# A change to a kernel

A Trainium2 kernel in raw Bass. Each change is traced through the code before it is run; then its result is given, and at the end why.

## The inputs

The reference program's inputs, by name, type and shape:

~~~text
L0_attn_u: float32 [8, 512, 256]
L0_attn_W_in: float32 [256, 1156]
L0_attn_conv_w: float32 [640, 4]
L0_attn_conv_b: float32 [640]
L0_attn_dt_bias: float32 [4]
L0_attn_A_log: float32 [4]
L0_attn_D: float32 [4]
L0_attn_norm_w: float32 [512]
L0_attn_W_out: float32 [512, 256]
L0_ffn_router_w: float32 [16, 256]
L0_ffn_w_gate: float32 [16, 256, 176]
L0_ffn_w_up: float32 [16, 256, 176]
L0_ffn_w_down: float32 [16, 176, 256]
L0_ffn_sh_gate: float32 [256, 704]
L0_ffn_sh_up: float32 [256, 704]
L0_ffn_sh_down: float32 [704, 256]
L0_ffn_sh_gate_w: float32 [256, 1]
~~~

## The kernel

This version passes the check below. Parts that the changes do not touch are left out, as marked.

~~~python
import numpy as np
import concourse.bass as bass
from concourse import mybir
from contextlib import ExitStack
BATCH, SEQ, D_MODEL = 8, 512, 256
TOKENS = BATCH * SEQ
HEADS, HEAD_DIM, STATE = 4, 128, 64
D_INNER = HEADS * HEAD_DIM
TAPS = 4
EXPERTS, TOP_K, I_MOE, I_SHARED = 16, 4, 176, 704
LN_EPS = 1e-5
P = 128
KD = D_MODEL // P
CHUNK = 128
QS = SEQ // CHUNK
# ... lines 16 to 18 left out
XBC_TILES = (D_INNER + 2 * STATE) // P
# ... lines 20 to 28 left out
def sandwich_kernel(nc, u, w_in, w_out, small_d,
# ... lines 30 to 34 left out
    def sem(name):
        if name not in sems:
            sems[name] = whole.enter_context(nc.semaphore(name))
        return sems[name]
# ... lines 39 to 42 left out
    with whole:
        x1_dram = nc.dram_tensor("x1_scratch", (TILES, P, D_MODEL), F32, kind="Internal").ap()
        def alloc(stack, name, shape, dt=F32):
            return stack.enter_context(nc.sbuf_tensor(name, shape, dt))
# ... lines 47 to 52 left out
        with ExitStack() as st:
            win_hi = alloc(st, "win_hi", [P, KD, W_IN_COLS], F32R)
            win_lo = alloc(st, "win_lo", [P, KD, W_IN_COLS], F32R)
            wo_hi = alloc(st, "wo_hi", [P, HEADS, D_MODEL], F32R)
# ... lines 57 to 63 stand in the diff
            after = XBC_TILES * TAPS
            conv_bias = small[:, after:after + XBC_TILES]
            after += XBC_TILES
            norm_col, dtb_row, alog_row, d_row = (
# ... lines 68 to 74 stand in the diff
            dt_rows = alloc(st, "dt_rows", [HEADS, SEQ])
            dt_y = alloc(st, "dt_y", [P, QS * HEADS])
            dt_neg = alloc(st, "dt_neg", [P, QS * HEADS])
            dt_nabs = alloc(st, "dt_nabs", [P, QS * HEADS])
            dt_e = alloc(st, "dt_e", [P, QS * HEADS])
# ... lines 80 to 108 stand in the diff
            xn2 = alloc(st, "xn2", [P, D_MODEL])
            st1 = alloc(st, "st1", [P, 6]); mv1 = alloc(st, "mv1", [P, 2])
# ... lines 111 to 117 left out
            wo_scaled = gate_z[1][:].rearrange("p a b -> p (a b)")[:, HEADS * D_MODEL:2 * HEADS * D_MODEL].rearrange(
                "p (k n) -> p k n", k=HEADS)
            def bank(name, dt=F32):
                return st.enter_context(nc.psum_tensor(name, [P, 512], dt))
            pa = [bank("pa0"), bank("pa1")]
# ... lines 123 to 149 stand in the diff
                        b = p * 2 + par
                        for s in ORDER:
# ... lines 152 to 171 stand in the diff
                    sp.dma_start(win_raw, w_in.rearrange("(k p) n -> p k n", p=P)).then_inc(sem("win_loaded"), 16)
                    def x_load(b):
                        sp.wait_ge(sem("x_normed"), b)
                        sp.dma_start(x_in[:], u_tiles(b)).then_inc(sem("x_loaded"), 16)
# ... lines 176 to 182 left out
                    for dst, src in consts:
                        sp.dma_start(dst, src).then_inc(sem("consts_loaded"), 16)
                    sp.dma_start(wo_raw, w_out.rearrange("(h p) n -> p h n", p=P)).then_inc(sem("wo_loaded"), 16)
# ... lines 186 to 188 left out
                    def v(b, par, q):
                        j = b * QS + q
                        sp.wait_ge(sem(f"x1_done{q % 2}"), b * 2 + q // 2)
                        sp.dma_start(x_res[q % 2][:], tile_of(x_tiles, j)).then_inc(sem(f"res_loaded{q % 2}"), 16)
                    def r(b, par, q):
                        j = b * QS + q
                        sp.wait_ge(sem(f"x1_done{q % 2}"), b * 2 + q // 2 + 1)
                        sp.dma_start(tile_of(x1_dram, j), x1[q % 2][:]).then_inc(sem(f"x1_stored{q % 2}"), 16)
                    def la(b):
# ... lines 198 to 201 left out
                    for i in range(2):
                        sp.wait_ge(sem(f"x1_stored{i}"), 16 * TILES // 2)
                @block.gpsimd
                def _(pool):
                    nc.gpsimd.memset(exponent[:], -0.5)
                    nc.gpsimd.memset(ones[:], 1.0).then_inc(sem("pool_consts"), 1)
                    pool.wait_ge(sem("pool_consts"), 1)
                    def la(b):
                        pool.wait_ge(sem("ve0_done"), b + 1)
# ... lines 211 to 235 stand in the diff
                    def r(b, par, q):
                        pool.wait_ge(sem("ve2_done"), b * QS + q + 1)
                        nc.gpsimd.tensor_tensor(rs2[:], ve2[:], exponent[:, 0:1], ALU.pow).then_inc(sem("rs2_done"), 1)
                    walk({**nothing, "la": la, "a": a, "b": bb, "v": v, "r": r}, pool.Fori)
                @block.scalar
                def _(act):
                    act.wait_ge(sem("consts_loaded"), 16 * 5)
                    act.wait_ge(sem("win_loaded"), 16)
                    nc.scalar.activation(win_hi[:], win_raw, ACT.Copy).then_inc(sem("win_hi_done"), 1)
                    nc.scalar.activation(rw_hi[:], rw_raw[:], ACT.Copy).then_inc(sem("rw_hi_done"), 1)
                    nc.scalar.activation(aneg_row[:], alog_row, ACT.Exp).then_inc(sem("a_exp"), 1)
# ... lines 247 to 251 left out
                    nc.scalar.activation(wo_hi[:], wo_scaled, ACT.Copy).then_inc(sem("wo_hi_done"), 1)
                    def lc(b):
# ... lines 254 to 276 stand in the diff
                            if kind == "dt":
                                if not (isinstance(b, int) and b == 0):
                                    act.wait_ge(sem("dtt_filled"), b)
                                nc.scalar.activation(dt_rows[:], src[0:HEADS, :], ACT.Copy).then_inc(free, 1)
# ... lines 281 to 313 stand in the diff
                        act.wait_ge(sem("xt_tok_filled"), j + 1)
                        act.wait_ge(sem("y_filled"), before(b, q))
                        act.wait_ge(sem("xw_done"), b * 3 + (0, 0, 1, 2)[q])
                        for h in range(HEADS):
                            last = nc.scalar.activation(xs[c][:, h, :], p_xt[:, h * P:(h + 1) * P], ACT.Copy, scale=dt[par][:, q * HEADS + h:q * HEADS + h + 1])
                        last.then_inc(sem("xs_done"), 1)
                        act.wait_ge(sem("seg_filled"), j + 1)
# ... lines 321 to 334 stand in the diff
                        act.wait_ge(sem("t2_filled"), j + 1)
                        nc.scalar.activation(xt_hi[:, :, bass.ds(j * P, P)], pa[1][:, 0:KD * P].rearrange("p (k n) -> p k n", k=KD), ACT.Copy).then_inc(sem("t2_hi_done"), 1)
                    walk({**nothing, "lc": lc, "s": s, "p": p, "a": a, "b": bb, "t": t}, act.Fori)
                @block.vector
                def _(dve):
# ... lines 340 to 342 left out
                    def setup():
                        dve.wait_ge(sem("win_hi_done"), 1)
                        nc.vector.tensor_tensor(win_lo[:], win_raw, f32(win_hi[:]), ALU.subtract).then_inc(sem("win_lo_done"), 1)
# ... lines 346 to 348 left out
                        nc.vector.tensor_scalar(aneg_row[:], aneg_row[:], -1.0, None, ALU.mult).then_inc(sem("a_neg"), 1)
                        dve.wait_ge(sem("wo_hi_done"), 1)
                        nc.vector.tensor_tensor(wo_lo[:], wo_scaled, f32(wo_hi[:]), ALU.subtract).then_inc(sem("wo_lo_done"), 1)
                    def la(b):
# ... lines 353 to 362 left out
                        nc.vector.tensor_scalar(ve0[:].unsqueeze(2), mv0[:, :, 1:2], LN_EPS, None, ALU.add).then_inc(sem("ve0_done"), 1)
                    def lb(b):
# ... lines 365 to 369 left out
                    def lc(b):
                        for k in range(KD):
                            dve.wait_ge(sem("xt_hi_done"), b * 2 + k + 1)
                            part = bass.ds(b * SEQ, SEQ)
# ... lines 374 to 390 stand in the diff
                        nc.vector.tensor_scalar(dt_neg[:], dt_y[:], -1.0, None, ALU.mult).then_inc(sem("dt_neg_done"), 1)
                        dve.wait_ge(sem("dt_neg_done"), b + 1)
                        nc.vector.tensor_tensor(dt_nabs[:], dt_y[:], dt_neg[:], ALU.min).then_inc(sem("dt_nabs_done"), 1)
                    def p(b, par):
                        dve.wait_ge(sem("dt_l_done"), b + 1)
                        nc.vector.scalar_tensor_tensor(dt[par][:], dt_y[:], 0.0, dt_l[:], ALU.max, ALU.add).then_inc(sem("dt_done"), 1)
                        dve.wait_ge(sem("dt_done"), b + 1)
                        nc.vector.tensor_tensor(a_dt[par][:].rearrange("p (q h) -> p q h", h=HEADS), dt[par][:].rearrange("p (q h) -> p q h", h=HEADS), aneg_row[:].unsqueeze(1).to_broadcast([P, QS, HEADS]), ALU.mult).then_inc(sem("a_dt_done"), 1)
                    def a(b, par, q):
                        j, c = b * QS + q, q % 2
                        dve.wait_ge(sem("misc_filled"), j + 1)
                        nc.vector.tensor_tensor(cb[c][:], p_misc[:, CB], causal[:], ALU.mult).then_inc(sem("cb_done"), 1)
                        dve.wait_ge(sem("cb_done"), j + 1)
                        dve.wait_ge(sem("decay_done"), j + 1)
                        dve.wait_ge(sem("y_filled"), before(b, q))
                        nc.vector.tensor_tensor(mix[c][:], decay[c][:], cb[c][:].unsqueeze(1).to_broadcast([P, HEADS, P]), ALU.mult).then_inc(sem("mix_done"), 1)
                    def bb(b, par, q):
                        j, c = b * QS + q, q % 2
                        dve.wait_ge(sem("y_filled"), j + 1)
                        if q < QS - 1:
# ... lines 411 to 423 stand in the diff
                        nc.vector.tensor_tensor(yg[:], y_sum[:], gate_z[par][:, :, q * P:(q + 1) * P], ALU.mult).then_inc(sem("yg_done"), 1)
                    def v(b, par, q):
                        j = b * QS + q
                        dve.wait_ge(sem("v_filled"), j + 1)
                        nc.vector.bn_stats(st1[:], pa[0][:, 0:D_MODEL]).then_inc(sem("st1_done"), 1)
                        nc.vector.tensor_scalar(sse[:], pa[0][:, D_MODEL:D_MODEL + 1], 1.0 / D_INNER, LN_EPS, ALU.mult, ALU.add).then_inc(sem("sse_done"), 1)
# ... lines 430 to 434 left out
                        nc.vector.scalar_tensor_tensor(ve1[:], sse[:], LN_EPS, mv1[:, 1:2], ALU.mult, ALU.add).then_inc(sem("ve1_done"), 1)
                    def r(b, par, q):
                        j, c = b * QS + q, q % 2
                        dve.wait_ge(sem("rs1_done"), j + 1)
                        nc.vector.tensor_scalar(shifted[:], pa[0][:, 0:D_MODEL], mv1[:, 0:1], rs1[:], ALU.subtract, ALU.mult).then_inc(sem("pa0_free"), 1)
# ... lines 440 to 442 left out
                        nc.vector.tensor_tensor(x1[c][:], x_res[c][:], shifted[:], ALU.add).then_inc(sem(f"x1_done{c}"), 1)
# ... lines 444 to 449 left out
                        nc.vector.tensor_scalar(ve2[:], mv2[:, 1:2], LN_EPS, None, ALU.add).then_inc(sem("ve2_done"), 1)
                    def n(b, par, q):
# ... lines 452 to 454 left out
                        nc.vector.tensor_scalar(xn2[:], x1[c][:], mv2[:, 0:1], rs2[:], ALU.subtract, ALU.mult).then_inc(sem("xn2_done"), 1)
                    def t(b, par, q):
# ... lines 457 to 459 left out
                        nc.vector.tensor_tensor(xt_lo[:, :, part], pa[1][:, 0:KD * P].rearrange("p (k n) -> p k n", k=KD), f32(xt_hi[:, :, part]), ALU.subtract).then_inc(sem("pa1_free"), 1)
                    walk({**nothing, "la": la, "lb": lb, "lc": lc, "s": s, "p": p, "a": a, "b": bb, "v": v, "r": r, "n": n, "t": t}, dve.Fori)
                @block.tensor
                def _(pe):
# ... lines 464 to 469 left out
                    def lc(b):
                        pe.wait_ge(sem("x_normed"), b + 1)
                        for k in range(KD):
                            pe.wait_ge(sem(f"pa{k}_free"), use_l(b, k) - 1)
# ... lines 474 to 483 stand in the diff
                            elif kind == "z":
                                c0, w = m * P, P
                            else:
                                c0, w = D_INNER + m * P, P
                            for k in range(KD):
                                part = bass.ds(b * SEQ, SEQ)
# ... lines 490 to 495 stand in the diff
                        hold(pe)
                        for q in range(QS):
                            last = nc.tensor.transpose(p_misc[:, 192 + q * HEADS:192 + (q + 1) * HEADS], dt_rows[:, q * P:(q + 1) * P], ident[0:HEADS, 0:HEADS])
                        last.then_inc(sem("dtt_filled"), 1)
                    def a(b, par, q):
                        j, c = b * QS + q, q % 2
                        ts = slice(q * P, (q + 1) * P)
                        if q == 0:
                            if not (isinstance(b, int) and b == BATCH - 1):
                                pe.wait_ge(sem("dt_y_done"), b + 2)
                            pe.wait_ge(sem("silu_done"), (b + 1) * XBC_TILES)
                            pe.wait_ge(sem("a_dt_done"), b + 1)
# ... lines 508 to 516 stand in the diff
                            last = nc.tensor.transpose(p_xt[:, h * P:(h + 1) * P], xbc[par][:, h, ts], ident[:])
                        last.then_inc(sem("xt_tok_filled"), 1)
                        pe.wait_ge(sem("am_done"), j + 1)
# ... lines 520 to 528 stand in the diff
                        pe.wait_ge(sem("xs_done"), j + 1)
                        pe.wait_ge(sem("mix_done"), j + 1)
                        pe.wait_ge(sem("y_sum_done"), j)
                        if q:
                            pe.wait_ge(sem("ce_c_done"), b * 3 + q)
                            pe.wait_ge(sem("state_done"), b * 3 + q)
# ... lines 535 to 556 stand in the diff
                    def t(b, par, q):
# ... lines 558 to 564 left out
        with ExitStack() as st:
# ... lines 566 to 569 left out
            with ExitStack() as rt:
                logit_rows = [alloc(rt, f"logit_rows{i}", [GATES, SEQ]) for i in range(2)]
                logits = alloc(rt, "logits", [P, TILES, GATES])
                index = alloc(rt, "index", [P, EXPERTS])
# ... lines 574 to 596 left out
                with nc.Block() as block:
                    @block.sync
                    def _(sp):
                        for dst, src in ((index[:], index_d), (spread[:], spread_d.bitcast(BF16))):
                            sp.dma_start(dst, src).then_inc(sem("router_consts"), 16)
# ... lines 602 to 832 left out
            with ExitStack() as fi:
# ... lines 834 to 842 left out
                with nc.Block() as block:
# ... lines 844 to 850 left out
                    def _(act):
# ... lines 852 to 855 left out
                        for i in range(2):
                            act.wait_ge(sem(f"out_stored{i}"), 16 * (BATCH // 2))
# ... lines 858 to 864 left out
                    def _(dve):
                        with dve.Fori(0, BATCH // 2) as p:
                            for i in range(2):
# ... lines 868 to 876 left out
                                nc.vector.tensor_scalar(vef[i][:].unsqueeze(2), mvf[i][:, :, 1:2], LN_EPS, None, ALU.add).then_inc(sem(f"vef_done{i}"), 1)
                            for i in range(2):
# ... lines 879 to 885 left out
                                nc.vector.tensor_tensor(final[i][:], normed[i][:], x1_in[i][:], ALU.add).then_inc(sem(f"final_done{i}"), 1)
_SHAPE_CONSTS = ("ident", "causal", "later", "index", "spread")
def _layout(inputs):
# ... lines 889 to 894 left out
    ups = [np.concatenate([r, s], axis=1).reshape(KD, P, CHUNKS, P) for r, s in zip(routed, shared)]
    down = np.concatenate([of("ffn_w_down").reshape(wide, D_MODEL),
                           np.pad(of("ffn_sh_down"), ((0, pad), (0, 0)))]).reshape(CHUNKS, P, D_MODEL)
    moe = np.concatenate([np.transpose(w, (2, 1, 0, 3)).reshape(CHUNKS, P, KD * P) for w in ups] + [down], axis=2)
# ... lines 899 to 906 stand in the diff
    spread = (np.tile(one, (PARTS, 1)).view(np.uint32) >> 16).astype(np.uint16).reshape(PARTS * GATES, CHUNKS, P)
    index = np.tile(np.arange(EXPERTS, dtype=np.float32), (P, 1))
    small = np.concatenate(
        [np.transpose(of("attn_conv_w").reshape(XBC_TILES, P, TAPS), (1, 0, 2)).reshape(P, -1),
         of("attn_conv_b").reshape(XBC_TILES, P).T, of("attn_norm_w").reshape(HEADS, P).T]
        + [np.tile(of("attn_" + n), (P, 1)) for n in ("dt_bias", "A_log", "D")], axis=1)
    return {**{"attn_" + n: of("attn_" + n) for n in ("u", "W_in", "W_out")}, "small": small, "gates": gates, "moe": moe,
            "ident": np.eye(P, dtype=np.float32), "causal": causal, "later": later, "index": index, "spread": spread}
def kernel(**inputs):
# ... lines 916 to 919 left out
    for name, a in _layout(inputs).items():
        a = np.ascontiguousarray(a)
        arrays[f"in_{name}"] = a
        args.append(nc.dram_tensor(f"in_{name}", a.shape, mybir.dt.from_np(a.dtype), kind="ExternalInput").ap())
    args.append(nc.dram_tensor("out_0", (BATCH, SEQ, D_MODEL), mybir.dt.float32, kind="ExternalOutput").ap())
# ... lines 925 to 927 left out
~~~

## The check

Each version is built for the chip and then run in the instruction-level simulator with its race detector on. The run must end, and the outputs must be finite and agree with the reference within bounds. A version can fail by a data race, a semaphore race, a deadlock, NaN or inf, wrong values, a read of memory that it has not written, or a refusal by the build. The simulator fills memory that was never written with NaN and refuses most reads of bytes that still belong to an earlier tile.

## Change 1, to the kernel above

~~~diff
--- before.py
+++ after.py
@@ -57,7 +57,7 @@
             wo_lo = alloc(st, "wo_lo", [P, HEADS, D_MODEL], F32R)
             rw_raw = alloc(st, "rw_raw", [P, KD, GATES])
             causal = alloc(st, "causal", [P, P])
-            later = alloc(st, "later", [P, P + STATE])
+            later = alloc(st, "later", [P, P])
             ones = alloc(st, "ones", [P, P])
             small = alloc(st, "small", [P, XBC_TILES * (TAPS + 1) + 4 * HEADS])
             conv_taps = small[:, 0:XBC_TILES * TAPS].rearrange("p (m k) -> p m k", k=TAPS)
@@ -68,7 +68,7 @@
                 small[:, after + i * HEADS:after + (i + 1) * HEADS] for i in range(4))
             aneg_row = alloc(st, "aneg_row", [P, HEADS])
             xbc = [alloc(st, f"xbc{i}", [P, XBC_TILES, SEQ]) for i in range(2)]
-            c_act = [alloc(st, f"c_act{i}", [STATE, SEQ]) for i in range(2)]
+            c_act = [alloc(st, f"c_act{i}", [P, SEQ]) for i in range(2)]
             gate_z = [alloc(st, f"gate_z{i}", [P, HEADS, SEQ]) for i in range(2)]
             conv_in = [alloc(st, f"conv_in{i}", [P, TAPS - 1 + SEQ]) for i in range(2)]
             conv_acc = [alloc(st, f"conv_acc{i}", [P, SEQ]) for i in range(2)]
@@ -80,29 +80,32 @@
             dt_l = alloc(st, "dt_l", [P, QS * HEADS])
             dt = [alloc(st, f"dt{i}", [P, QS * HEADS]) for i in range(2)]
             a_dt = [alloc(st, f"a_dt{i}", [P, QS * HEADS]) for i in range(2)]
-            carry = [alloc(st, f"carry{i}", [STATE, QS * HEADS]) for i in range(2)]
+            carry = [alloc(st, f"carry{i}", [P, QS * 2]) for i in range(2)]
             x_in = alloc(st, "x_in", [P, QS, D_MODEL])
             x_norm = alloc(st, "x_norm", [P, QS, D_MODEL])
             st0 = alloc(st, "st0", [P, QS, 6])
             mv0 = alloc(st, "mv0", [P, QS, 2])
             ve0 = alloc(st, "ve0", [P, QS])
             rs0 = alloc(st, "rs0", [P, QS])
-            am = [alloc(st, f"am{i}", [P, HEADS, P + STATE]) for i in range(2)]
+            am = [alloc(st, f"am{i}", [P, HEADS, P]) for i in range(2)]
+            am_all = [alloc(st, f"am_all{i}", [P, 2, 2, STATE]) for i in range(2)]
             decay = [alloc(st, f"decay{i}", [P, HEADS, P]) for i in range(2)]
             mix = [alloc(st, f"mix{i}", [P, HEADS, P]) for i in range(2)]
             xs = [alloc(st, f"xs{i}", [P, HEADS, P]) for i in range(2)]
             xw = alloc(st, "xw", [P, HEADS, P])
             cb = [alloc(st, f"cb{i}", [P, P]) for i in range(2)]
-            ce = [alloc(st, f"ce{i}", [STATE, HEADS, P]) for i in range(2)]
-            ce_c = [alloc(st, f"ce_c{i}", [STATE, HEADS, P]) for i in range(2)]
+            ce = [alloc(st, f"ce{i}", [P, 2, P]) for i in range(2)]
             b_tok = [alloc(st, f"b_tok{i}", [P, STATE]) for i in range(2)]
-            state = alloc(st, "state", [STATE, HEADS, P])
-            state_dec = alloc(st, "state_dec", [STATE, HEADS, P])
+            state = alloc(st, "state", [P, 2, P])
+            state_dec = alloc(st, "state_dec", [P, 2, P])
+            xd = [alloc(st, f"xd{i}", [P, HEADS, P]) for i in range(2)]
             y_sum = alloc(st, "y_sum", [P, HEADS, P])
             yg = alloc(st, "yg", [P, HEADS, P])
             yg_hi = [alloc(st, f"yg_hi{i}", [P, HEADS, P], F32R) for i in range(2)]
             yg_lo = [alloc(st, f"yg_lo{i}", [P, HEADS, P], F32R) for i in range(2)]
             ysq = alloc(st, "ysq", [P, HEADS, P])
+            sq_pair = alloc(st, "sq_pair", [P, 2, P])
+            sq_sum = [alloc(st, f"sq_sum{i}", [P, P]) for i in range(2)]
             x_res = [alloc(st, f"x_res{i}", [P, D_MODEL]) for i in range(2)]
             shifted = alloc(st, "shifted", [P, D_MODEL])
             x1 = [alloc(st, f"x1_{i}", [P, D_MODEL]) for i in range(2)]
@@ -123,27 +126,35 @@
             p_seg, p_cum, p_y, p_state, p_xt, p_misc = (
                 bank(n) for n in ("p_seg", "p_cum", "p_y", "p_state", "p_xt", "p_misc"))
             CB, BT = slice(0, P), slice(P, P + STATE)
-            DTT, TOT = slice(192, 192 + QS * HEADS), slice(224, 224 + QS * HEADS)
-            ORDER = ["s", "p", "a0", "a1", "b0", "v0", "a2", "r0", "b1", "n0", "v1", "a3", "r1", "t0",
-                     "b2", "n1", "v2", "b3", "la", "r2", "t1", "n2", "lb", "lc", "v3", "r3", "t2",
-                     "n3", "t3"]
+            DTT = slice(192, 192 + QS * HEADS)
+            ORDER = ["s0", "a0", "a1", "b0", "p", "a2", "b1", "v0", "a3", "r0", "b2", "n0", "v1",
+                     "la", "r1", "t0", "b3", "lb", "n1", "v2", "r2", "t1", "lc", "n2", "v3", "t2",
+                     "r3", "s1", "n3", "t3"]
+            def late(b, first):
+                return isinstance(b, int) and b >= first
+            def base(b):
+                return b * 10 + 7 - late(b, BATCH - 1)
             def use_s(b, n):
-                return n // 2 + 3 if isinstance(b, int) and b == 0 else b * 10 - 2 + n // 2
-            def after_s(b):
-                return 76 if isinstance(b, int) and b == BATCH - 1 else b * 10 + 12
+                if isinstance(b, int) and b == 0:
+                    return n // 2 + 3
+                if n < NT // 2:
+                    return b * 10 - 2 + n // 2
+                return b * 10 - 3 - late(b, BATCH - 1) + (6 + (n - 3) // 2 if n % 2 else 8 + (n - 4) // 2)
             def use_v(b, q):
-                return after_s(b) + q + 1 + (q == 3 and not (isinstance(b, int) and b >= BATCH - 2))
+                return base(b) + q + 1 + 3 * (not late(b, BATCH - 1)) + (q == 3 and not late(b, BATCH - 2))
             def use_t(b, q):
-                return after_s(b) + q + 1 + (q >= 2 and not (isinstance(b, int) and b >= BATCH - 2))
+                return (base(b) + q + 1 + 2 * (not late(b, BATCH - 1)) + (q >= 2 and not late(b, BATCH - 2))
+                        + 3 * (q == 3 and not late(b, BATCH - 1)))
             def use_l(b, k):
-                return b + 1 if isinstance(b, int) and b < 2 else b * 10 - 4 - k
+                return b + 1 if isinstance(b, int) and b < 2 else b * 10 - 6 - 2 * k
             def before(b, q):
                 return b * QS + max(q - 1, 0)
             def walk(stages, loop):
                 for b in range(2):
                     for s in ("la", "lb", "lc"):
                         stages[s](b)
-                stages["s"](0, 0)
+                stages["s"](0, 0, 0)
+                stages["s"](0, 0, 1)
                 stages["p"](0, 0)
                 def pair(p, last):
                     for par in range(2):
@@ -152,20 +163,22 @@
                             if s[0] == "l":
                                 if not last:
                                     stages[s](b + 2)
-                            elif s in "sp":
+                            elif s[0] in "sp":
                                 if not (last and par == 1):
-                                    stages[s](b + 1, 1 - par)
+                                    stages[s[0]](b + 1, 1 - par, *map(int, s[1:]))
                             else:
                                 stages[s[0]](b, par, int(s[1]))
                 with loop(0, BATCH // 2 - 1) as p:
                     pair(p, False)
                 pair(BATCH // 2 - 1, True)
             nothing = {s: (lambda *a: None) for s in ("la", "lb", "lc", "s", "p", "a", "b", "v", "r", "n", "t")}
-            TILE_ORDER = [("dt", 0)]
+            CONV_ORDER = [HEADS, *range(HEADS)]
+            TILE_ORDER = [("dt", 0), ("x", HEADS)]
             for m in range(HEADS):
-                TILE_ORDER += [("z", m), ("x", m)]
-            TILE_ORDER.append(("x", HEADS))
+                TILE_ORDER += [("x", m), ("z", m)]
             NT = len(TILE_ORDER)
+            def tiles(half):
+                return list(enumerate(TILE_ORDER))[half * NT // 2:(half + 1) * NT // 2]
             with nc.Block() as block:
                 @block.sync
                 def _(sp):
@@ -211,25 +224,31 @@
                         nc.gpsimd.tensor_tensor(rs0[:], ve0[:], exponent[:], ALU.pow).then_inc(sem("rs0_done"), 1)
                     def a(b, par, q):
                         j, c = b * QS + q, q % 2
-                        if q:
-                            pool.wait_ge(sem("ce_done"), j + 1)
-                            pool.wait_ge(sem("y_filled"), before(b, q))
-                            nc.gpsimd.tensor_tensor(ce_c[c][:], ce[c][:], c_act[par][:, q * P:(q + 1) * P].unsqueeze(1).to_broadcast([STATE, HEADS, P]), ALU.mult).then_inc(sem("ce_c_done"), 1)
                         if q < QS - 1:
                             pool.wait_ge(sem("xs_done"), j + 1)
                             pool.wait_ge(sem("decay_done"), j + 1)
                             pool.wait_ge(sem("state_filled"), b * 3 + q)
                             nc.gpsimd.tensor_tensor(xw[:], xs[c][:], decay[c][:, :, P - 1:P].to_broadcast([P, HEADS, P]), ALU.mult).then_inc(sem("xw_done"), 1)
+                        if q:
+                            pool.wait_ge(sem("ce_done"), j + 1)
+                            nc.gpsimd.tensor_tensor(ce[c][:], ce[c][:], c_act[par][:, q * P:(q + 1) * P].unsqueeze(1).to_broadcast([P, 2, P]), ALU.mult).then_inc(sem("ce_c_done"), 1)
+                        pool.wait_ge(sem("silu_done"), (b + 1) * XBC_TILES)
+                        pool.wait_ge(sem("y_sum_done"), before(b, q))
+                        nc.gpsimd.tensor_tensor(xd[c][:], xbc[par][:, 0:HEADS, q * P:(q + 1) * P], d_row.unsqueeze(2).to_broadcast([P, HEADS, P]), ALU.mult).then_inc(sem("xd_done"), 1)
                     def bb(b, par, q):
                         j, c = b * QS + q, q % 2
                         if 0 < q < QS - 1:
                             pool.wait_ge(sem("state_done"), b * 3 + q)
                             pool.wait_ge(sem("carry_done"), b + 1)
-                            nc.gpsimd.tensor_tensor(state_dec[:], state[:], carry[par][:, q * HEADS:(q + 1) * HEADS].unsqueeze(2).to_broadcast([STATE, HEADS, P]), ALU.mult).then_inc(sem("state_dec_done"), 1)
+                            nc.gpsimd.tensor_tensor(state_dec[:], state[:], carry[par][:, q * 2:(q + 1) * 2].unsqueeze(2).to_broadcast([P, 2, P]), ALU.mult).then_inc(sem("state_dec_done"), 1)
                         pool.wait_ge(sem("yg_hi_done"), j + 1)
                         pool.wait_ge(sem("yg_done"), j + 1)
                         pool.wait_ge(sem("v_filled"), before(b, q))
                         nc.gpsimd.tensor_tensor(yg_lo[c][:], yg[:], f32(yg_hi[c][:]), ALU.subtract).then_inc(sem("yg_lo_done"), 1)
+                        pool.wait_ge(sem("ysq_done"), j + 1)
+                        nc.gpsimd.tensor_tensor(sq_pair[:], ysq[:, 0:2, :], ysq[:, 2:4, :], ALU.add).then_inc(sem("sq_pair_done"), 1)
+                        pool.wait_ge(sem("sq_pair_done"), j + 1)
+                        nc.gpsimd.tensor_tensor(sq_sum[c][:], sq_pair[:, 0, :], sq_pair[:, 1, :], ALU.add).then_inc(sem("sq_sum_done"), 1)
                     def v(b, par, q):
                         pool.wait_ge(sem("ve1_done"), b * QS + q + 1)
                         nc.gpsimd.tensor_tensor(rs1[:], ve1[:], exponent[:, 0:1], ALU.pow).then_inc(sem("rs1_done"), 1)
@@ -254,23 +273,25 @@
                         for k in range(KD):
                             act.wait_ge(sem("xt_filled"), b * 2 + k + 1)
                             nc.scalar.activation(xt_hi[:, k, bass.ds(b * SEQ, SEQ)], pa[k][:], ACT.Copy).then_inc(sem("xt_hi_done"), 1)
-                    def s(b, par):
-                        waiting = []
-                        def silu(m):
-                            act.wait_ge(sem("conv_done"), b * XBC_TILES + m + 1)
-                            src = conv_acc[m % 2]
-                            if m < HEADS:
-                                nc.scalar.activation(xbc[par][:, m, :], src[:], ACT.Silu).then_inc(sem("silu_done"), 1)
+                    def silu(b, par, o):
+                        m = CONV_ORDER[o]
+                        act.wait_ge(sem("conv_done"), b * XBC_TILES + o + 1)
+                        src = conv_acc[o % 2]
+                        if m < HEADS:
+                            nc.scalar.activation(xbc[par][:, m, :], src[:], ACT.Silu).then_inc(sem("silu_done"), 1)
+                        else:
+                            nc.scalar.activation(xbc[par][0:STATE, m, :], src[0:STATE, :], ACT.Silu)
+                            nc.scalar.activation(c_act[par][0:STATE, :], src[STATE:P, :], ACT.Silu)
+                            nc.scalar.activation(c_act[par][STATE:P, :], src[STATE:P, :], ACT.Silu).then_inc(sem("silu_done"), 1)
+                    def s(b, par, half):
+                        if half == 0:
+                            if not isinstance(b, int) or b > 1:
+                                act.wait_ge(sem("y_filled"), (b - 1) * QS)
+                                act.wait_ge(sem("yg_done"), (b - 1) * QS)
                             else:
-                                nc.scalar.activation(xbc[par][0:STATE, m, :], src[0:STATE, :], ACT.Silu)
-                                nc.scalar.activation(c_act[par][:], src[STATE:P, :], ACT.Silu).then_inc(sem("silu_done"), 1)
-                        if not isinstance(b, int) or b > 1:
-                            act.wait_ge(sem("y_filled"), (b - 1) * QS)
-                            act.wait_ge(sem("yg_done"), (b - 1) * QS)
-                        else:
-                            act.wait_ge(sem("wo_lo_done"), 1)
-                            act.wait_ge(sem("win_lo_done"), 1)
-                        for n, (kind, m) in enumerate(TILE_ORDER):
+                                act.wait_ge(sem("wo_lo_done"), 1)
+                                act.wait_ge(sem("win_lo_done"), 1)
+                        for n, (kind, m) in tiles(half):
                             act.wait_ge(sem("proj_filled"), b * NT + n + 1)
                             src = pa[n % 2]
                             free = sem(f"pa{n % 2}_free")
@@ -281,33 +302,37 @@
                             elif kind == "z":
                                 nc.scalar.activation(gate_z[par][:, m, :], src[:], ACT.Silu).then_inc(free, 1)
                             else:
-                                act.wait_ge(sem("conv_done"), b * XBC_TILES + max(m - 1, 0))
-                                if isinstance(b, int) and b == 0 and m < 2:
+                                o = CONV_ORDER.index(m)
+                                act.wait_ge(sem("conv_done"), b * XBC_TILES + max(o - 1, 0))
+                                if isinstance(b, int) and b == 0 and o == 0:
                                     act.wait_ge(sem("pads_zero"), 1)
-                                nc.scalar.activation(conv_in[m % 2][:, TAPS - 1:], src[:], ACT.Copy).then_inc(sem("conv_in_done"), 1)
-                                act.wait_ge(sem("silu_done"), b * XBC_TILES + max(m - 1, 0))
-                                nc.scalar.activation(conv_acc[m % 2][:], src[:], ACT.Identity, bias=conv_bias[:, m:m + 1], scale=conv_taps[:, m, TAPS - 1:TAPS]).then_inc(free, 1)
-                                waiting.append(m)
-                                if len(waiting) > 1:
-                                    silu(waiting.pop(0))
-                        for m in waiting:
-                            silu(m)
+                                nc.scalar.activation(conv_in[o % 2][:, TAPS - 1:], src[:], ACT.Copy).then_inc(sem("conv_in_done"), 1)
+                                act.wait_ge(sem("silu_done"), b * XBC_TILES + max(o - 1, 0))
+                                nc.scalar.activation(conv_acc[o % 2][:], src[:], ACT.Identity, bias=conv_bias[:, m:m + 1], scale=conv_taps[:, m, TAPS - 1:TAPS]).then_inc(free, 1)
+                                if o:
+                                    silu(b, par, o - 1)
+                        if half:
+                            silu(b, par, XBC_TILES - 1)
                     def p(b, par):
+                        if isinstance(b, int) and b == 0:
+                            nc.scalar.preload_act_table_set("natural_log_exp_and_others")
                         act.wait_ge(sem("dt_nabs_done"), b + 1)
                         nc.scalar.activation(dt_e[:], dt_nabs[:], ACT.Exp).then_inc(sem("dt_e_done"), 1)
                         act.wait_ge(sem("dt_e_done"), b + 1)
                         nc.scalar.activation(dt_l[:], dt_e[:], ACT.Ln, bias=1.0).then_inc(sem("dt_l_done"), 1)
                     def a(b, par, q):
                         j, c = b * QS + q, q % 2
+                        if q == 0:
+                            nc.scalar.preload_act_table_set("natural_log_exp_and_others")
                         act.wait_ge(sem("a_dt_done"), b + 1)
                         act.wait_ge(sem("seg_filled"), before(b, q))
                         for h in range(HEADS):
-                            last = nc.scalar.activation(am[c][:, h, :], later[:], ACT.Copy, scale=a_dt[par][:, q * HEADS + h:q * HEADS + h + 1])
-                        last.then_inc(sem("am_done"), 1)
+                            nc.scalar.activation(am[c][:, h, :], later[:], ACT.Copy, scale=a_dt[par][:, q * HEADS + h:q * HEADS + h + 1])
+                        nc.scalar.activation(am_all[c][:], a_dt[par][:, q * HEADS:(q + 1) * HEADS].rearrange("p (h g) -> p g h", h=2).unsqueeze(3).to_broadcast([P, 2, 2, STATE]), ACT.Copy).then_inc(sem("am_done"), 1)
                         if q == 0:
                             act.wait_ge(sem("tot_filled"), b + 1)
                             act.wait_ge(sem("state_dec_done"), b * 2)
-                            nc.scalar.activation(carry[par][:], p_misc[0:STATE, TOT], ACT.Exp).then_inc(sem("carry_done"), 1)
+                            nc.scalar.activation(carry[par][:], p_state[:, 0:QS * 2], ACT.Exp).then_inc(sem("carry_done"), 1)
                         act.wait_ge(sem("cb_done"), j + 1)
                         act.wait_ge(sem("state_filled"), b * 3 + (0, 0, 1, 2)[q])
                         nc.scalar.activation(b_tok[c][:], p_misc[:, BT], ACT.Copy).then_inc(sem("b_tok_done"), 1)
@@ -321,14 +346,15 @@
                         act.wait_ge(sem("mix_done"), before(b, q))
                         nc.scalar.activation(decay[c][:].rearrange("p h l -> p (h l)"), p_seg[:], ACT.Exp).then_inc(sem("decay_done"), 1)
                         act.wait_ge(sem("ce_c_done"), b * 3 + (0, 0, 0, 1)[q])
-                        nc.scalar.activation(ce[c][:].rearrange("p h l -> p (h l)"), p_cum[0:STATE, :], ACT.Exp).then_inc(sem("ce_done"), 1)
+                        act.wait_ge(sem("y_filled"), before(b, q))
+                        nc.scalar.activation(ce[c][:].rearrange("p h l -> p (h l)"), p_cum[:, 0:2 * P], ACT.Exp).then_inc(sem("ce_done"), 1)
                     def bb(b, par, q):
                         j, c = b * QS + q, q % 2
                         act.wait_ge(sem("yg_done"), j + 1)
                         act.wait_ge(sem("v_filled"), before(b, q))
                         act.wait_ge(sem("yg_lo_done"), before(b, q))
                         nc.scalar.activation(yg_hi[c][:], yg[:], ACT.Copy).then_inc(sem("yg_hi_done"), 1)
-                        act.wait_ge(sem("v_filled"), j)
+                        act.wait_ge(sem("sq_pair_done"), j)
                         nc.scalar.activation(ysq[:], yg[:], ACT.Square).then_inc(sem("ysq_done"), 1)
                     def t(b, par, q):
                         j = b * QS + q
@@ -374,17 +400,21 @@
                             nc.vector.tensor_tensor(xt_lo[:, k, part], pa[k][:], f32(xt_hi[:, k, part]), ALU.subtract).then_inc(sem(f"pa{k}_free"), 1)
                         if isinstance(b, int) and b == 1:
                             setup()
-                    def s(b, par):
-                        for m in range(XBC_TILES):
-                            dve.wait_ge(sem("conv_in_done"), b * XBC_TILES + m + 1)
-                            slot = TILE_ORDER.index(("x", m))
+                    def s(b, par, half):
+                        for slot, (kind, m) in tiles(half):
+                            if kind != "x":
+                                continue
+                            o = CONV_ORDER.index(m)
+                            dve.wait_ge(sem("conv_in_done"), b * XBC_TILES + o + 1)
                             dve.wait_ge(sem(f"pa{slot % 2}_free"), use_s(b, slot))
                             for k in range(TAPS - 1):
-                                last = nc.vector.scalar_tensor_tensor(conv_acc[m % 2][:], conv_in[m % 2][:, k:k + SEQ], conv_taps[:, m, k:k + 1], conv_acc[m % 2][:], ALU.mult, ALU.add)
+                                last = nc.vector.scalar_tensor_tensor(conv_acc[o % 2][:], conv_in[o % 2][:, k:k + SEQ], conv_taps[:, m, k:k + 1], conv_acc[o % 2][:], ALU.mult, ALU.add)
                                 if k < TAPS - 2:
                                     last.then_inc(sem("tap_done"), 1)
-                                    dve.wait_ge(sem("tap_done"), (b * XBC_TILES + m) * (TAPS - 2) + k + 1)
+                                    dve.wait_ge(sem("tap_done"), (b * XBC_TILES + o) * (TAPS - 2) + k + 1)
                             last.then_inc(sem("conv_done"), 1)
+                        if half:
+                            return
                         dve.wait_ge(sem("dtt_filled"), b + 1)
                         nc.vector.tensor_tensor(dt_y[:].rearrange("p (q h) -> p q h", h=HEADS), p_misc[:, DTT].rearrange("p (q h) -> p q h", h=HEADS), dtb_row.unsqueeze(1).to_broadcast([P, QS, HEADS]), ALU.add).then_inc(sem("dt_y_done"), 1)
                         dve.wait_ge(sem("dt_y_done"), b + 1)
@@ -411,13 +441,12 @@
                             dve.wait_ge(sem("state_filled"), b * 3 + q + 1)
                             if q:
                                 dve.wait_ge(sem("state_dec_done"), b * 2 + q)
-                                nc.vector.tensor_tensor(state[:], state_dec[:], p_state[0:STATE, :].rearrange("p (h l) -> p h l", h=HEADS), ALU.add).then_inc(sem("state_done"), 1)
+                                nc.vector.tensor_tensor(state[:], state_dec[:], p_state[:, 0:2 * P].rearrange("p (h l) -> p h l", h=2), ALU.add).then_inc(sem("state_done"), 1)
                             else:
-                                nc.vector.tensor_copy(state[:], p_state[0:STATE, :].rearrange("p (h l) -> p h l", h=HEADS)).then_inc(sem("state_done"), 1)
+                                nc.vector.tensor_copy(state[:], p_state[:, 0:2 * P].rearrange("p (h l) -> p h l", h=2)).then_inc(sem("state_done"), 1)
                         dve.wait_ge(sem("yg_done"), j)
-                        for h in range(HEADS):
-                            last = nc.vector.scalar_tensor_tensor(y_sum[:, h, :], xbc[par][:, h, q * P:(q + 1) * P], d_row[:, h:h + 1], p_y[:, h * P:(h + 1) * P], ALU.mult, ALU.add)
-                        last.then_inc(sem("y_sum_done"), 1)
+                        dve.wait_ge(sem("xd_done"), j + 1)
+                        nc.vector.tensor_tensor(y_sum[:], xd[c][:], p_y[:].rearrange("p (h l) -> p h l", h=HEADS), ALU.add).then_inc(sem("y_sum_done"), 1)
                         dve.wait_ge(sem("y_sum_done"), j + 1)
                         dve.wait_ge(sem("yg_lo_done"), j)
                         dve.wait_ge(sem("ysq_done"), j)
@@ -474,10 +503,10 @@
                             for q in range(QS):
                                 last = nc.tensor.transpose(pa[k][:, q * P:(q + 1) * P], x_norm[:, q, k * P:(k + 1) * P], ident[:])
                             last.then_inc(sem("xt_filled"), 1)
-                    def s(b, par):
+                    def s(b, par, half):
                         if isinstance(b, int) and b == 0:
                             pe.wait_ge(sem("win_lo_done"), 1)
-                        for n, (kind, m) in enumerate(TILE_ORDER):
+                        for n, (kind, m) in tiles(half):
                             pe.wait_ge(sem(f"pa{n % 2}_free"), use_s(b, n) - 1)
                             if kind == "dt":
                                 c0, w = DT_COL, HEADS
@@ -490,6 +519,8 @@
                                 last = three(pa[n % 2][0:w, :], win_hi[:, k, c0:c0 + w], win_lo[:, k, c0:c0 + w],
                                              xt_hi[:, k, part], xt_lo[:, k, part], k == 0, k == KD - 1)
                             last.then_inc(sem("proj_filled"), 1)
+                        if half:
+                            return
                         if not (isinstance(b, int) and b == 0):
                             pe.wait_ge(sem("cb_done"), (b - 1) * QS)
                             pe.wait_ge(sem("b_tok_done"), (b - 1) * QS)
@@ -508,9 +539,12 @@
                         pe.wait_ge(sem("cb_done"), j)
                         pe.wait_ge(sem("b_tok_done"), j)
                         if q == 0:
-                            nc.tensor.matmul(p_misc[0:STATE, TOT], ones[:, 0:STATE], a_dt[par][:], start=True, stop=True).then_inc(sem("tot_filled"), 1)
-                            pe.wait_ge(sem("carry_done"), b + 1)
-                        nc.tensor.matmul(p_misc[:, CB], xbc[par][0:STATE, HEADS, ts], c_act[par][:, ts], start=True, stop=True)
+                            pe.wait_ge(sem("state_done"), b * 3)
+                            totals = a_dt[par][:].rearrange("p (q h g) -> p h q g", h=2, g=2)
+                            for half in range(2):
+                                last = nc.tensor.matmul(p_state[half * STATE:(half + 1) * STATE, 0:QS * 2], ones[:, 0:STATE], totals[:, half], start=True, stop=True)
+                            last.then_inc(sem("tot_filled"), 1)
+                        nc.tensor.matmul(p_misc[:, CB], xbc[par][0:STATE, HEADS, ts], c_act[par][0:STATE, ts], start=True, stop=True)
                         nc.tensor.transpose(p_misc[:, BT], xbc[par][0:STATE, HEADS, ts], ident[0:STATE, 0:STATE]).then_inc(sem("misc_filled"), 1)
                         pe.wait_ge(sem("xs_done"), j)
                         for h in range(HEADS):
@@ -520,9 +554,9 @@
                         pe.wait_ge(sem("decay_done"), j)
                         pe.wait_ge(sem("ce_done"), j)
                         for h in range(HEADS):
-                            nc.tensor.matmul(p_seg[:, h * P:(h + 1) * P], am[c][:, h, 0:P], causal[:], start=True, stop=True)
-                        for h in range(HEADS):
-                            last = nc.tensor.matmul(p_cum[0:STATE, h * P:(h + 1) * P], am[c][:, h, P:], causal[:], start=True, stop=True)
+                            nc.tensor.matmul(p_seg[:, h * P:(h + 1) * P], am[c][:, h, :], causal[:], start=True, stop=True)
+                        for g in range(2):
+                            last = nc.tensor.matmul(p_cum[:, g * P:(g + 1) * P], am_all[c][:, g].rearrange("p h n -> p (h n)"), causal[:], start=True, stop=True)
                         last.then_inc(sem("seg_filled"), 1)
                     def bb(b, par, q):
                         j, c = b * QS + q, q % 2
@@ -535,22 +569,26 @@
                         for h in range(HEADS):
                             last = nc.tensor.matmul(p_y[:, h * P:(h + 1) * P], xs[c][:, h, :], mix[c][:, h, :], start=True, stop=(q == 0))
                             if q:
-                                last = nc.tensor.matmul(p_y[:, h * P:(h + 1) * P], state[:, h, :], ce_c[c][:, h, :], start=False, stop=True)
+                                rows = slice(h // 2 * STATE, (h // 2 + 1) * STATE)
+                                last = nc.tensor.matmul(p_y[:, h * P:(h + 1) * P], state[rows, h % 2, :], ce[c][rows, h % 2, :], start=False, stop=True)
                         last.then_inc(sem("y_filled"), 1)
                         if q < QS - 1:
                             pe.wait_ge(sem("xw_done"), b * 3 + q + 1)
                             pe.wait_ge(sem("b_tok_done"), j + 1)
                             pe.wait_ge(sem("state_done"), b * 3 + q)
-                            nc.tensor.matmul(p_state[0:STATE, :], b_tok[c][:], xw[:].rearrange("p h l -> p (h l)"), start=True, stop=True).then_inc(sem("state_filled"), 1)
+                            if q == 0:
+                                pe.wait_ge(sem("carry_done"), b + 1)
+                            for half in range(2):
+                                last = nc.tensor.matmul(p_state[half * STATE:(half + 1) * STATE, 0:2 * P], b_tok[c][:], xw[:, 2 * half:2 * half + 2, :].rearrange("p h l -> p (h l)"), start=True, stop=True)
+                            last.then_inc(sem("state_filled"), 1)
                     def v(b, par, q):
                         j, c = b * QS + q, q % 2
                         if isinstance(b, int) and b == 0 and q == 0:
                             pe.wait_ge(sem("wo_lo_done"), 1)
                         pe.wait_ge(sem("pa0_free"), use_v(b, q) - 1)
-                        pe.wait_ge(sem("ysq_done"), j + 1)
+                        pe.wait_ge(sem("sq_sum_done"), j + 1)
                         pe.wait_ge(sem("yg_lo_done"), j + 1)
-                        for h in range(HEADS):
-                            nc.tensor.matmul(pa[0][:, D_MODEL:D_MODEL + 1], ysq[:, h, :], ones[:, 0:1], start=(h == 0), stop=(h == HEADS - 1))
+                        nc.tensor.matmul(pa[0][:, D_MODEL:D_MODEL + 1], sq_sum[c][:], ones[:, 0:1], start=True, stop=True)
                         for h in range(HEADS):
                             last = three(pa[0][:, 0:D_MODEL], yg_hi[c][:, h, :], yg_lo[c][:, h, :], wo_hi[:, h, :], wo_lo[:, h, :], h == 0, h == HEADS - 1)
                         last.then_inc(sem("v_filled"), 1)
@@ -899,8 +937,7 @@
     gates = np.concatenate([of("ffn_router_w").T, of("ffn_sh_gate_w")], axis=1)
     t = np.arange(P)
     causal = (t[:, None] <= t[None, :]).astype(np.float32)
-    later = np.concatenate([1 - causal.T, np.ones((P, STATE), np.float32)], axis=1)
-    later[:, :P] = (t[:, None] > t[None, :]).astype(np.float32)
+    later = (t[:, None] > t[None, :]).astype(np.float32)
     unit = np.arange(CHUNKS * P)
     gate_of = np.minimum(unit // I_MOE, EXPERTS)
     one = (np.arange(GATES)[:, None] == gate_of[None, :]).astype(np.float32)
~~~

### Trace

1. Hunks in order.
- SBUF: `later` loses its ones columns; `c_act`, `carry`, `ce`, `state`, `state_dec` go to 128 partitions; `ce_c` goes; `am_all`, `xd`, `sq_pair`, `sq_sum` arrive.
- Schedule: new `ORDER`, `s` split into halves, new `use_*` formulas, `CONV_ORDER`, `tiles`.
- Pool: `xw` before `ce`, in-place `ce`, `xd`, two square sums.
- Scalar: `silu` by `o`, table preloads, `am_all`, `carry` from `p_state`, new waits on `ce` and `ysq`.
- Vector: `s` by half, `state` from `p_state[:, 0:2 * P]`, one `y_sum` add.
- Tensor: totals in `p_state`, two `p_cum` matmuls, row-sliced `state`/`ce`, split `p_state`, `sq_sum` in `v`.
- Layout: `later` is 128 wide.

2. Space per partition: `later` -256 B, `carry` -64, `am` -2048, `am_all` +2048, `ce` -2048, `ce_c` -4096, `state` and `state_dec` -2048, `xd` +4096, `sq_pair` +1024, `sq_sum` +1024. Net -2368 B. No growth.

3. Do the `pa` counts hold? `NT` is 10; half 0 is n=0..4, half 1 n=5..9. The prologue makes 2+5=7 uses of each bank. In body b, pa0 takes 3 (`s0`), v0, v1, v2, lc, v3, 2 (`s1`): 10. pa1 takes 2, t0, t1, lc, t2, 3, t3: 10.
- b=0, pa0: `s0` 8..10, v0..v2 11..13, lc(2) 14, v3 15, n=6 16. `use_v(0,0)`=7+1+3=11; `use_l(2,0)`=14; `use_v(0,3)`=7+4+3+1=15; `use_s(1,6)`=10-3+8+1=16. Equal.
- b=0, pa1: t0 10, lc 12, t2 13, n=5 14, t3 17. The formulas give 10, 12, 13, 14, 17.
- b=6, without lc: v3 is 74, n=6 is 75, t2 72, n=5 73, t3 76; the formulas agree. b=7 starts at base 76, v0=77, t0=77. All counts close.

4. Does the conv ring survive the split? o=0,1,2 fall in half 0; silu(2) is issued at o=3 in half 1. `silu_done` for o=3 needs 5b+2, and silu 0 and 1 are issued; o=4 needs 5b+3, after silu(2). `conv_done` at o needs o-1 earlier convs, all from earlier DVE work. No cycle. `silu_done` at (b+1)*5 for `a(b)` comes from `s1` in the previous body, before `a0`.

5. Head indexing. `am_all` puts head 2h+g at partitions 64h, column block g. `p_cum` then holds head h at rows h//2, block h%2, as `ce[rows, h % 2, :]` reads. `xw[:, 2 * half:2 * half + 2]` fills `state` alike. `totals[:, half]` gives columns (q, g), matching `carry[par][:, q * 2:(q + 1) * 2]`. All 128 partitions of each are written before they are read.

6. Row tiles in one bank: `p_y` gets K=64 matmuls at rows 0 (h=0,1) and 64 (h=2,3). The Trainium skill's PSUM page says writes from different row tiles into one bank collide when concurrent. Between h=1's half-row and h=2's half-row matmul stands the full 128-row `xs`/`mix` matmul, and matmuls complete in order. The `p_state` halves write different column quadrants, whose written-bits are independent there. Closed.

7. `p_state` reuse. The totals wait `state_done` b*3, so the previous batch's reads are over. Scalar reads after `tot_filled`; PE's first state matmul waits `carry_done` b+1. `p_misc` no longer holds totals, and `a0` still waits `dt_y_done` b+2. Closed.

8. In-place `ce`: Scalar writes after `y_filled` before(b,q). At q=3 that is 4b+2, so chunk 1's readers are done; at q=0 and 1 it is 4b. Pool waits `ce_done` j+1 and PE waits `ce_c_done` b*3+q. The product is read only after it is made.

9. `xd[c]`: Pool waits `y_sum_done` before(b,q), so the reader two chunks back is finished; at a2 that needs b0, which `ORDER` places earlier. The overwrite of `xbc` in s(b+1) waits `yg_done` b*QS, behind `y_sum` and so behind `xd`. `sq_sum[c]` is protected by `v_filled` before(b,q).

10. Is `sq_pair`, a single buffer, protected? Pool writes it after `ysq_done` j+1, waits `sq_pair_done` j+1, and reads it into `sq_sum[c]` with `sq_sum_done`. The next `bb` writes it again. Which wait covers the read of chunk j? Take j=4b, next 4b+1. Between them Pool runs a2, waiting `xs_done`, `decay_done`, `state_filled`, `ce_done`, `silu_done`, `y_sum_done`. Then b1 waits `state_done`, `carry_done`, `yg_hi_done`, `yg_done`, `v_filled` 4b and `ysq_done` 4b+2.

11. Any indirect cover? `sq_sum_done` is waited on only by PE in `v`, and v0 stands after b1 in `ORDER`. Scalar's `ysq` waits `sq_pair_done` j, which is the write and not the later read. DVE's `yg` waits `yg_lo_done` and `ysq_done`. No chain starts at `sq_sum(4b)` before `sq_pair(4b+1)`; b1 to b2 is alike, as v1 follows b2.

12. Does Pool order suffice? The GPSIMD page says a core starts instruction N+1 once it finishes its share of N, so on silicon the same partitions look safe. The kernel, however, waits for same-engine overwrites elsewhere: Scalar waits `silu_done` before rewriting the `conv_acc` its own `silu` read, and DVE waits `yg_done` j before rewriting the `y_sum` its own `yg` read. Those waits serve no other engine. This overwrite has no counterpart.

13. `ysq` itself closes, as `sq_pair_done` j covers its reader. Table preloads touch no data.

14. Counts, indexing, banks and stage order all close, and no deadlock appears. The open item is the unordered read-then-overwrite of `sq_pair` on Pool, present on every batch. Whether the detector accepts Pool's program order there is the uncertainty; the explicit same-engine waits elsewhere tilt the forecast to a reported data race.

Verdict before the run: it fails with a data race (chance of passing: 45 in 100).

### Result

The version failed with a data race.

~~~text
PsumBankConflict: PSUM bank conflict (core 0): PE WRITE(p_y) and the earlier PE WRITE(p_y) both use PSUM bank 4, partitions 0-31, and nothing orders them: the earlier instruction is PE instruction #162 and engine PE is only synchronized with PE instructions through #146. PSUM collision: two Tensor Engine matmuls from different row tiles (stationary operands at SBUF partitions 0 and 64, tiling mode 64x128) write the same PSUM bank quadrant (partitions 0-127 and 0-127) without ordering. The PE array runs different row tiles of one tiling mode concurrently; on trn2 this is NRT error 1004 (PSUM_COLLISION) at 4 or more fp32 columns per matmul and silently wrong sums at 1-2 columns.
Prior Instruction I-3146 :  PE Matmult out=[dt.float32@p_y_set+128:[[512, 128], [1, 128]]] in=[dt.float32@ce1_set+128:[[256, 64], [1, 128]], dt.float32@state_set+128:[[256, 64], [1, 128]]] start_tensor_calc=False stop_tensor_calc=True tile_size=(64, 128) tile_position=(0, 0) 
Current Instruction I-3148 :  PE Matmult out=[dt.float32@p_y_set+256:[[512, 128], [1, 128]]] in=[dt.float32@ce1_set+16384:[[256, 64], [1, 128]], dt.float32@state_set+16384:[[256, 64], [1, 128]]] start_tensor_calc=False stop_tensor_calc=True tile_size=(64, 128) tile_position=(64, 0) 
~~~

## Trying a fix

Step 6 named this hazard but closed it wrongly. The message: I-3146 (h=1, rows 0-63, columns from 128) and I-3148 (h=2, rows 64-127, columns from 256) write `p_y`, bank 4, as different row tiles of mode 64x128, while PE is synchronized only through #146. The new slice `state[rows, h % 2, :]` created the second row tile; h=1 is #162, and the full-row `xs` matmul between them is no wait. A repair can hold h=2's sliced matmul until h=1's completes. A semaphore there keeps the row packing and needs no bank. The next chunk is ordered by `y_sum_done`; no other printed matmul pair splits rows. Pool trusts program order likewise: `sq_pair` is rewritten without a wait on its reader, step 12's open item, so `sq_sum_done` is waited on.

~~~diff
--- before.py
+++ after.py
@@ -247,4 +247,5 @@
                         nc.gpsimd.tensor_tensor(yg_lo[c][:], yg[:], f32(yg_hi[c][:]), ALU.subtract).then_inc(sem("yg_lo_done"), 1)
                         pool.wait_ge(sem("ysq_done"), j + 1)
+                        pool.wait_ge(sem("sq_sum_done"), j)
                         nc.gpsimd.tensor_tensor(sq_pair[:], ysq[:, 0:2, :], ysq[:, 2:4, :], ALU.add).then_inc(sem("sq_pair_done"), 1)
                         pool.wait_ge(sem("sq_pair_done"), j + 1)
@@ -571,5 +572,9 @@
                             if q:
                                 rows = slice(h // 2 * STATE, (h // 2 + 1) * STATE)
+                                if h == 2:
+                                    pe.wait_ge(sem("y_half_done"), b * 3 + q)
                                 last = nc.tensor.matmul(p_y[:, h * P:(h + 1) * P], state[rows, h % 2, :], ce[c][rows, h % 2, :], start=False, stop=True)
+                                if h == 1:
+                                    last.then_inc(sem("y_half_done"), 1)
                         last.then_inc(sem("y_filled"), 1)
                         if q < QS - 1:
~~~

Each batch increments `y_half_done` at q=1, 2, 3, so b * 3 + q counts exactly the h=1 matmul just issued; h=2's sliced write then follows it, and h=3 is behind h=2 in the same row tile. The Pool wait counts j earlier sums, all issued already. Neither wait can deadlock. One semaphore is added and no memory. The remaining risk is a later fault in the many unexecuted steps, such as another reuse hidden by this early stop; passing is likelier than not. Chance of passing: 70 in 100.

The patched version passed the check.

The run confirms that a wait between the two row tiles satisfies the checker; the patched version was not run on a chip. The patch cures the reported fault; a wait before h=2's full-row matmul would order more. The Pool wait was not run alone and is redundant: "rewritten without a wait on its reader" misses an indirect chain through `state_dec_done` and `rs1_done`, so it is no second slip.

## Why change 1 failed

The rule, from the message and the Trainium skill's PSUM page: different row tiles of one tiling mode must not write one bank quadrant at the same time, and software must order them. Before the change `state` had only 64 rows, so every head's carried matmul sat in the same row tile and queue order was enough. Across chunks, `y_filled` and `y_sum_done` already order the tiles.

The trace in hindsight. The verdict was right but its cause was wrong: steps 10 to 12 and 14 blamed `sq_pair`, while the race is in `p_y`.

Step 6 is false where it closes `p_y`. It named the right pair and the right hazard, then took "matmuls complete in order" as a closure; the checker reports that nothing orders the two.

Step 14 is false where it says "Counts, indexing, banks and stage order all close": bank 4 does not. Its open item, an unordered overwrite of `sq_pair`, is false too, as shown next.

Steps 10 and 11 are right that no wait on `sq_sum_done` covers the overwrite of `sq_pair` at b1 or b2, but step 11 is false in finding no indirect cover. Pool issues the `state_dec` of b1 after `sq_sum(4b)`; DVE waits `state_dec_done` before that chunk's `yg`, and Pool waits `yg_hi_done`, which follows `yg`, before `sq_pair(4b+1)`. The step b1 to b2 is alike. Before b3, DVE's r1 waits for the `rs1_done` that Pool raises in v1, after b2; before the next b0, r3 and v3 do the same.

The patched version adds a direct wait there, so its pass does not show whether the checker would accept Pool's program order alone, which was step 12's doubt. Both accesses span all 128 partitions, so each core meets its own share in order.

The recounted space sum (-2368 B) and the `pa` counts hold.

To carry over. When a change splits a contraction over row tiles, check that matmuls from different row tiles of one tiling mode that write the same PSUM bank quadrant are ordered by a semaphore wait, direct or through another engine, or by an explicit drain; issue order with a full-row matmul in between did not satisfy the checker here.
